# A change to a kernel

A Trainium2 kernel in Tile for eight cores. Each change is traced through the code before it is run; then its result is given, and at the end why.

## The inputs

From the reference program:

~~~python
kernel_name = 'mk_recurrent_d2_jaxref_r4_5bc175'
~~~

The reference program's inputs, by name, type and shape, before any split over the cores:

~~~text
L0_attn_x: bfloat16 [4, 1024, 256]
L0_attn_Wz: bfloat16 [256, 256]
L0_attn_bz: bfloat16 [256]
L0_attn_Wh: bfloat16 [256, 256]
L0_attn_bh: bfloat16 [256]
L0_ffn_gate_weight: bfloat16 [16, 256]
L0_ffn_e_bias: bfloat16 [16]
L0_ffn_gate_proj: bfloat16 [16, 128, 256]
L0_ffn_up_proj: bfloat16 [16, 128, 256]
L0_ffn_down_proj: bfloat16 [16, 256, 128]
L1_attn_theta: bfloat16 [16, 16]
L1_attn_W_c: bfloat16 [256, 256]
L1_attn_b_c: bfloat16 [256]
L1_ffn_router_w: bfloat16 [16, 256]
L1_ffn_correction_bias: bfloat16 [16]
L1_ffn_gate_w: bfloat16 [16, 256, 64]
L1_ffn_up_w: bfloat16 [16, 256, 64]
L1_ffn_down_w: bfloat16 [16, 64, 256]
L1_ffn_shared_gate_w: bfloat16 [512, 256]
L1_ffn_shared_up_w: bfloat16 [512, 256]
L1_ffn_shared_down_w: bfloat16 [256, 512]
~~~

## The kernel

This version passes the check below.

~~~python
from contextlib import ExitStack
import numpy as np
import concourse.bass as bass
from concourse import mybir
from concourse.libnrt import (
    PhysicalAddress,
    get_dma_mask_from_physical,
    logical_to_physical_core_id,
)
from concourse.masks import make_identity
BF = mybir.dt.bfloat16
F32 = mybir.dt.float32
I32 = mybir.dt.int32
ACT = mybir.ActivationFunctionType
OP = mybir.AluOpType
AX = mybir.AxisListType
ENG = mybir.EngineType
MESH = ("core_a", "core_b")
GROUPS = [list(range(8))]
BIG = 3.0e38
TWO_PI = 6.283185307179586
TINY = 1.0e-30
UP_ON_ACT = ((1, 0, 3), (1, 1, 1), (1, 1, 5), (1, 1, 0), (1, 1, 2), (1, 1, 3))
def input_shard_spec():
    return {"L0_attn_x": (MESH, "hbm", None)}
def route(arm, rank):
    node = arm.node_id_4
    lg = arm.logical - arm.logical % 8 + rank
    src = logical_to_physical_core_id(arm.logical % 128, node & 1, trn_type="TRN2")
    dst = logical_to_physical_core_id(lg % 128, node & 1, trn_type="TRN2")
    pa = PhysicalAddress.from_phys(dst, node_id=node)
    return pa, get_dma_mask_from_physical(src, dst)
def kernel(tc, ins, outs):
    nc = tc.nc
    out = outs[0]
    x_d = ins["L0_attn_x"]
    pid = nc.partition_id()
    V, A, G, P, S = nc.vector, nc.scalar, nc.gpsimd, nc.tensor, nc.sync
    masks = np.zeros((8, 17, 2), np.float32)
    for r in range(8):
        for k in range(2):
            masks[r, 2 * (r - 1) + k if r % 2 else 16, k] = 1.0
    mask_d = nc.inline_tensor(masks.reshape(8, 34), name="carry_mask")
    cT_d = nc.dram_tensor("combT_scratch", [3, 16, 256], BF, kind="Internal")
    def flat(name, pat):
        return ins[name][:].rearrange(pat)
    with (
        tc.tile_pool(name="w", bufs=1) as wp,
        tc.tile_pool(name="act", bufs=1) as ap,
        tc.tile_pool(name="rot", bufs=3) as rp,
        tc.tile_pool(name="small", bufs=2) as sp,
        tc.tile_pool(name="ps", bufs=2, space=bass.MemoryType.PSUM) as pp,
        ExitStack() as order,
    ):
        order.enter_context(tc.manual_schedule())
        xt = ap.tile([128, 4, 256], BF, name="xt")
        for hf in range(2):
            (S if hf == 0 else A).dma_start(
                out=xt[:, 2 * hf : 2 * hf + 2, :],
                in_=x_d[0, 256 * hf : 256 * hf + 256, :].rearrange("(t p) c -> p t c", p=128),
            )
        ident = wp.tile([128, 128], BF, name="ident")
        make_identity(nc, ident[:])
        nhalf = wp.tile([128, 2], F32, name="nhalf")
        G.memset(nhalf[:], -0.5)
        junk = wp.tile([128, 512], BF, name="junk")
        V.memset(junk[:], 0.0)
        tiny = wp.tile([128, 1], F32, name="tiny")
        V.memset(tiny[:], TINY)
        warm = wp.tile([128, 1], F32, name="warm")
        A.activation(warm[:], tiny[:], ACT.Sigmoid)
        hall = ap.tile([17, 128], F32, name="hall")
        V.memset(hall[:], 2.0)
        gs = wp.tile([128, 4, 8], F32, name="gs")
        V.memset(gs[:], -BIG)
        top2 = wp.tile([128, 4, 4, 8], F32, name="top2")
        V.memset(top2[:], 2.0e38)
        top4 = wp.tile([128, 4, 2, 8], F32, name="top4")
        V.memset(top4[:], 2.0e38)
        def vec2(name):
            t = wp.tile([128, 2], BF, name=name + "_b")
            with nc.allow_non_contiguous_dma(reason="bias columns"):
                G.dma_start(out=t[:], in_=ins[name][:].rearrange("(k p) -> p k", p=128))
            return t
        def row(name, n):
            t = wp.tile([128, n], BF, name=name + "_r")
            G.dma_start(out=t[:], in_=ins[name][:].unsqueeze(0).to_broadcast([128, n]))
            return t
        gwT = wp.tile([128, 2, 16], BF, name="gwT")
        wzT = wp.tile([128, 2, 256], BF, name="wzT")
        whT = wp.tile([128, 2, 256], BF, name="whT")
        gpT = wp.tile([128, 2, 2048], BF, name="gpT")
        upT = wp.tile([128, 2, 2048], BF, name="upT")
        dnT = wp.tile([128, 1, 4096], BF, name="dnT")
        gp_f = flat("L0_ffn_gate_proj", "e i h -> (e i) h")
        up_f = flat("L0_ffn_up_proj", "e i h -> (e i) h")
        dn_f = flat("L0_ffn_down_proj", "e h i -> (e h) i")
        T_ = S.dma_start_transpose
        def l0_weights(lo, hi, what):
            s, s2 = slice(lo, hi), slice(2 * lo, 2 * hi)
            if "g" in what:
                T_(out=gpT[:, :, s], in_=gp_f[s, :])
                T_(out=upT[:, :, s], in_=up_f[s, :])
            if "d" in what:
                T_(out=dnT[:, :, s2], in_=dn_f[s2, :])
        l0_weights(0, 512, "g")
        T_(out=gwT[:], in_=ins["L0_ffn_gate_weight"][:])
        T_(out=wzT[:], in_=ins["L0_attn_Wz"][:])
        T_(out=whT[:], in_=ins["L0_attn_Wh"][:])
        l0_weights(512, 1024, "g")
        l0_weights(1024, 2048, "g")
        rwT = wp.tile([128, 2, 16], BF, name="rwT")
        sgT = wp.tile([128, 2, 512], BF, name="sgT")
        suT = wp.tile([128, 2, 512], BF, name="suT")
        sdT = wp.tile([128, 4, 256], BF, name="sdT")
        wcT = wp.tile([128, 2, 256], BF, name="wcT")
        gw1 = wp.tile([128, 2, 16, 64], BF, name="gw1")
        uw1 = wp.tile([128, 2, 16, 64], BF, name="uw1")
        dw1 = wp.tile([128, 8, 256], BF, name="dw1")
        eb_r = row("L0_ffn_e_bias", 16)
        bz_b = vec2("L0_attn_bz")
        bh_b = vec2("L0_attn_bh")
        sel16 = wp.tile([16, 16, 128], BF, name="sel16")
        V.tensor_copy(sel16[:], ident[0:16, 0:16].unsqueeze(2).to_broadcast([16, 16, 128]))
        sel64 = wp.tile([16, 16, 64], BF, name="sel64")
        def ln_stats(src, tag, mid=None):
            st = sp.tile([128, 2, 6], F32, name="st" + tag, tag="st")
            mv = sp.tile([128, 2, 2], F32, name="mv" + tag, tag="mv")
            for t in range(2):
                V.bn_stats(out=st[:, t, :], in_=src[:, t, :])
            if mid:
                mid()
            for t in range(2):
                V.bn_aggr(out=mv[:, t, :], in_=st[:, t, :])
            rs = sp.tile([128, 2], F32, name="rs" + tag, tag="rs")
            ve = sp.tile([128, 2], F32, name="ve" + tag, tag="ve")
            V.tensor_scalar(out=ve[:], in0=mv[:, :, 1], scalar1=1e-5, scalar2=None, op0=OP.add)
            G.tensor_tensor(out=rs[:], in0=ve[:], in1=nhalf[:], op=OP.pow)
            return mv, rs
        def ln_apply(src, mv, rs, tag, dve_tiles):
            nm = sp.tile([128, 2], F32, name="nmr" + tag, tag="nmr")
            V.scalar_tensor_tensor(out=nm[:], in0=mv[:, :, 0], scalar=-1.0, in1=rs[:], op0=OP.mult, op1=OP.mult)
            xn = sp.tile([128, 2, 256], BF, name="xn" + tag, tag="xn")
            for t in range(2):
                if t in dve_tiles:
                    V.tensor_scalar(
                        out=xn[:, t, :], in0=src[:, t, :], scalar1=mv[:, t, 0:1], scalar2=rs[:, t : t + 1],
                        op0=OP.subtract, op1=OP.mult,
                    )
                else:
                    A.activation(xn[:, t, :], src[:, t, :], ACT.Identity, bias=nm[:, t : t + 1], scale=rs[:, t : t + 1])
            return xn
        def ln_transpose(xn, dst, hf, tag, eng):
            pt = pp.tile([128, 2, 2, 128], BF, name="pt" + tag, tag="m")
            for t in range(2):
                for k in range(2):
                    P.transpose(out=pt[:, k, t, :], in_=xn[:, t, 128 * k : 128 * k + 128], identity=ident[:])
            (V.tensor_copy if eng == "v" else A.copy)(
                dst[:, :, 256 * hf : 256 * hf + 256], pt[:].rearrange("p k t c -> p k (t c)")
            )
        def router_logits(xnT, wT, t0, nt, layer):
            tg = "L%d%d" % (layer, t0)
            lg = pp.tile([128, nt, 16], F32, name="lg" + tg, tag="m")
            for t in range(nt):
                for k in range(2):
                    c0 = 128 * (t0 + t)
                    P.matmul(lg[:, t, :], lhsT=xnT[:, k, c0 : c0 + 128], rhs=wT[:, k, :], start=k == 0, stop=k == 1)
            sl = sp.tile([128, nt, 16], F32, name="sl" + tg, tag="sl")
            if layer == 0:
                A.activation(sl[:], lg[:], ACT.Sigmoid)
            else:
                A.activation(sl[:], lg[:], ACT.Silu, bias=tiny[:])
            return lg, sl
        def router_pick(lg, sl, bias, t0, nt, layer, mid=None):
            tg = "L%d%d" % (layer, t0)
            def T(shape, nm):
                return sp.tile(shape, F32, name=nm + tg, tag=nm)
            if layer == 0:
                sc = sl
            else:
                sc = T([128, nt, 16], "sc")
                V.tensor_scalar(out=sc[:], in0=lg[:], scalar1=TINY, scalar2=None, op0=OP.add)
                V.reciprocal(out=sc[:], in_=sc[:])
                V.tensor_tensor(out=sc[:], in0=sc[:], in1=sl[:], op=OP.mult)
            sb = T([128, nt, 16], "sb")
            V.tensor_tensor(out=sb[:], in0=sc[:], in1=bias, op=OP.add)
            v = sb[:].rearrange("p t (g a b) -> p (t g) a b", g=4, a=2, b=2)
            hi = T([128, 4 * nt, 2], "hi")
            lo = T([128, 4 * nt, 2], "lo")
            V.tensor_tensor(out=hi[:], in0=v[:, :, :, 0], in1=v[:, :, :, 1], op=OP.max)
            V.tensor_tensor(out=lo[:], in0=v[:, :, :, 0], in1=v[:, :, :, 1], op=OP.min)
            c3 = T([128, 4 * nt, 3], "c3")
            V.tensor_tensor(out=c3[:, :, 0], in0=hi[:, :, 0], in1=hi[:, :, 1], op=OP.add)
            V.tensor_tensor(out=c3[:, :, 1:3], in0=hi[:], in1=lo[:], op=OP.add)
            V.tensor_reduce(
                out=gs[:, 0:nt, 0:4], in_=c3[:].rearrange("p (t g) c -> p t g c", t=nt), axis=AX.X, op=OP.max
            )
            rep = T([128, nt, 8], "rep")
            tmp = T([128, nt, 16], "tmp")
            for t in range(nt):
                V.max(out=top2[:, t, 0, :], in_=gs[:, t, :])
            for t in range(nt):
                V.match_replace(
                    out=rep[:, t, :], in_to_replace=top2[:, t, :, 0:2], in_values=gs[:, t, :], imm_value=BIG
                )
            if mid:
                mid()
            tv = tmp[:].rearrange("p t (g a) -> p t g a", g=4)
            sv = sb[:].rearrange("p t (g a) -> p t g a", g=4)
            if layer == 0:
                gm = T([128, nt, 4], "gm")
                V.tensor_scalar(out=gm[:], in0=rep[:, :, 0:4], scalar1=1.0e38, scalar2=None, op0=OP.is_ge)
                V.tensor_tensor(out=tv, in0=sv, in1=gm[:].unsqueeze(3).to_broadcast([128, nt, 4, 4]), op=OP.mult)
            else:
                off = T([128, nt, 4], "off")
                V.tensor_scalar(
                    out=off[:], in0=rep[:, :, 0:4], scalar1=1.0e38, scalar2=-1.0e37, op0=OP.is_lt, op1=OP.mult
                )
                V.tensor_tensor(out=tv, in0=sv, in1=off[:].unsqueeze(3).to_broadcast([128, nt, 4, 4]), op=OP.add)
            rep4 = T([128, nt, 16], "rep4")
            for t in range(nt):
                V.max(out=top4[:, t, 0, :], in_=tmp[:, t, :])
            for t in range(nt):
                V.match_replace(
                    out=rep4[:, t, :], in_to_replace=top4[:, t, :, 0:4], in_values=tmp[:, t, :], imm_value=BIG
                )
            cmb = sp.tile([128, nt, 16], BF, name="cmb" + tg, tag="cmb")
            if layer == 0:
                V.scalar_tensor_tensor(out=cmb[:], in0=rep4[:], scalar=1.0e38, in1=sc[:], op0=OP.is_ge, op1=OP.mult)
                return cmb, rep4, sc
            return lambda: router_weights(rep4, sc, cmb, nt, T)
        def router_weights(rep4, sc, cmb, nt, T):
            sel = T([128, nt, 16], "sel")
            V.scalar_tensor_tensor(out=sel[:], in0=rep4[:], scalar=1.0e38, in1=sc[:], op0=OP.is_ge, op1=OP.mult)
            den = T([128, nt], "den")
            V.tensor_reduce(out=den[:], in_=sel[:], axis=AX.X, op=OP.add)
            V.tensor_scalar(out=den[:], in0=den[:], scalar1=1e-20, scalar2=None, op0=OP.add)
            V.reciprocal(out=den[:], in_=den[:])
            V.tensor_tensor(out=cmb[:], in0=sel[:], in1=den[:].unsqueeze(2).to_broadcast([128, nt, 16]), op=OP.mult)
            return cmb
        def send_half(cb, i, row=2):
            e = slice(8 * i, 8 * i + 8)
            S.dma_start(out=cb[:, e, :], in_=cT_d[row, e, :].unsqueeze(0).to_broadcast([128, 8, 256]))
        def router_send(cmb, t0, nt, layer, tag):
            tg = "L%d%d" % (layer, t0)
            n = nt * 128
            ctp = pp.tile([16, nt, 128], BF, name="ctp" + tg, tag=tag)
            for t in range(nt):
                P.transpose(out=ctp[:, t, :], in_=cmb[:, t, :], identity=ident[:])
            ct = sp.tile([16, n], BF, name="ct" + tg, tag="ct")
            A.copy(ct[:], ctp[:].rearrange("e t c -> e (t c)"))
            if layer == 0:
                cb = rp.tile([128, 16, 256], BF, name="cb01", tag="cb0", bufs=2)
                A.dma_start(
                    out=cT_d[1:3].rearrange("h e c -> e h c"), in_=ct[:].rearrange("e (h c) -> e h c", h=2)
                )
                l0_weights(0, 1024, "d")
                send_half(cbA, 0, 1)
                l0_weights(1024, 2048, "d")
                T_(out=rwT[:], in_=ins["L1_ffn_router_w"][:])
                T_(out=sgT[:], in_=ins["L1_ffn_shared_gate_w"][:])
                T_(out=suT[:], in_=ins["L1_ffn_shared_up_w"][:])
                T_(out=sdT[:], in_=ins["L1_ffn_shared_down_w"][:])
                T_(out=wcT[:], in_=ins["L1_attn_W_c"][:])
                send_half(cb, 0)
                return ct, cb
            if t0:
                return ct
            S.dma_start(out=cT_d[t0 // 2], in_=ct[:])
            cb = rp.tile([128, 8, 256], BF, name="cb1" + tg, tag="cb1", bufs=2)
            pr = cT_d[t0 // 2].rearrange("(j two) c -> two j c", two=2)
            for i in range(2):
                S.dma_start(out=cb[64 * i : 64 * i + 64], in_=pr[i].unsqueeze(0).to_broadcast([64, 8, 256]))
            return cb
        cbA = rp.tile([128, 16, 256], BF, name="cb00", tag="cb0", bufs=2)
        def cb_spread(j):
            pb = pp.tile([128, 2, 256], F32, name="pb", tag="m")
            for e in range(2):
                P.matmul(pb[:, e, :], lhsT=sel16[:, 2 * j + e, :], rhs=ct0[:, 0:256], start=True, stop=True)
            A.copy(cbA[:, 2 * j : 2 * j + 2, :], pb[:])
        def spread_combine(j):
            pb = pp.tile([128, 2, 256], F32, name="pb1", tag="m")
            for e in range(2):
                q = 2 * j + e
                P.matmul(
                    pb[:, e, :], lhsT=sel64[:, 2 * q : 2 * q + 2, :].rearrange("p a b -> p (a b)"), rhs=ct1[:],
                    start=True, stop=True,
                )
            hw = hws[1, 1, j]
            V.tensor_tensor(out=hw[:], in0=hw[:], in1=pb[:], op=OP.mult)
        xnT = ap.tile([128, 2, 512], BF, name="xnT")
        x1 = ap.tile([128, 4, 256], F32, name="x1")
        xn1T = ap.tile([128, 2, 512], BF, name="xn1T")
        cb1 = [None, None]
        ys = {}
        hws = {}
        gus = {}
        sgs = {}
        def gate_up(L, hf, j):
            gate_mm(L, hf, j)
            gate_act(L, hf, j)
            gate_mul(L, hf, j)
        def gate_mm(L, hf, j, parts=(0, 1)):
            hs = slice(256 * hf, 256 * hf + 256)
            if 0 in parts:
                gus[L, hf, j] = pp.tile([128, 2, 2, 256], F32, name="gu%d" % L, tag="gu")
            gu = gus[L, hf, j]
            for d in parts:
                ws = ((gpT, gw1, sgT), (upT, uw1, suT))[d]
                for e in range(2):
                    for k in range(2):
                        if L == 0:
                            c0 = 128 * (2 * j + e)
                            lhsT = ws[0][:, k, c0 : c0 + 128]
                        elif j < 4:
                            e0 = 4 * j + 2 * e
                            lhsT = ws[1][:, k, e0 : e0 + 2, :].rearrange("p e h -> p (e h)")
                        else:
                            c0 = 256 * (j - 4) + 128 * e
                            lhsT = ws[2][:, k, c0 : c0 + 128]
                        P.matmul(
                            gu[:, d, e, :], lhsT=lhsT, rhs=(xnT if L == 0 else xn1T)[:, k, hs], start=k == 0, stop=k == 1
                        )
        def gate_act(L, hf, j):
            gu = gus[L, hf, j]
            sg = rp.tile([128, 2, 256], BF, name="sg", tag="sg")
            A.activation(sg[:], gu[:, 0], ACT.Silu)
            up = gu[:, 1]
            if (L, hf, j) in UP_ON_ACT:
                up = rp.tile([128, 2, 256], BF, name="up", tag="up")
                A.copy(up[:], gu[:, 1])
            sgs[L, hf, j] = sg, up
        def gate_mul(L, hf, j):
            sg, up = sgs.pop((L, hf, j))
            hw = rp.tile([128, 2, 256], BF, name="hw", tag="hw", bufs=12)
            V.tensor_tensor(out=hw[:], in0=sg[:], in1=up if (L, hf, j) not in UP_ON_ACT else up[:], op=OP.mult)
            hws[L, hf, j] = hw
        def combine(L, hf, j, eng):
            hw = hws[L, hf, j]
            cb = (cb0 if L == 0 else cb1)[hf]
            eng.tensor_tensor(out=hw[:], in0=hw[:], in1=cb[:, 2 * j : 2 * j + 2, :], op=OP.mult)
        def down(L, hf, j, first=False, last=False):
            if first:
                ys[L, hf] = pp.tile([128, 2, 256], F32, name="y%d_%d" % (L, hf), tag="y")
            y, hw = ys[L, hf], hws[L, hf, j]
            for e in range(2):
                if L == 0:
                    rhs = dnT[:, 0, 256 * (2 * j + e) : 256 * (2 * j + e) + 256]
                else:
                    rhs = dw1[:, 2 * j + e, :] if j < 4 else sdT[:, 2 * (j - 4) + e, :]
                for t in range(2):
                    P.matmul(
                        y[:, t, :], lhsT=hw[:, e, 128 * t : 128 * t + 128], rhs=rhs,
                        start=first and e == 0 and t == 0, stop=last and e == 1 and t == 1, skip_group_check=True,
                    )
        def cdown(L, hf, j, first=False, last=False, eng=None):
            combine(L, hf, j, eng or G)
            down(L, hf, j, first, last)
        xh = [xt[:, 0:2, :], xt[:, 2:4, :]]
        wu = pp.tile([128, 2, 512], F32, name="wu", tag="gu")
        def keep_warm(dst, n):
            for _ in range(n):
                P.matmul(dst, lhsT=ident[:], rhs=junk[:], start=True, stop=True)
        keep_warm(wu[:, 0, :], 11)
        stA = ln_stats(xh[0], "a0")
        xns = []
        stB = ln_stats(xh[1], "a1", mid=lambda: xns.append(ln_apply(xh[0], *stA, "a0", (0,))))
        ln_transpose(xns[0], xnT, 0, "a0", "v")
        gate_mm(0, 0, 0)
        ln_transpose(ln_apply(xh[1], *stB, "a1", (0,)), xnT, 1, "a1", "v")
        th_b = wp.tile([128, 2], BF, name="th_b")
        with nc.allow_non_contiguous_dma(reason="theta columns"):
            G.dma_start(
                out=th_b[:],
                in_=ins["L1_attn_theta"][:].rearrange("h d -> (h d)").rearrange("(k p) -> p k", p=128),
            )
        mw = wp.tile([17, 2], F32, name="mw")
        with nc.allow_non_contiguous_dma(reason="mask column"):
            G.dma_start(out=mw[:], in_=mask_d[bass.ds(pid, 1), :].rearrange("o (n k) -> (o n) k", k=2))
        cb_r = row("L1_ffn_correction_bias", 16)
        bc_r = row("L1_attn_b_c", 256)
        ebf = wp.tile([128, 4, 16], F32, name="ebf")
        hbz = wp.tile([128, 2], F32, name="hbz")
        hbh = wp.tile([128, 2], F32, name="hbh")
        bh2 = wp.tile([128, 2], F32, name="bh2")
        t1 = ap.tile([128, 2, 512], F32, name="t1")
        wh2 = wp.tile([128, 2, 256], BF, name="wh2")
        G.tensor_copy(ebf[:], eb_r[:].unsqueeze(1).to_broadcast([128, 4, 16]))
        G.tensor_scalar(out=hbz[:], in0=bz_b[:], scalar1=0.5, scalar2=None, op0=OP.mult)
        G.tensor_scalar(out=hbh[:], in0=bh_b[:], scalar1=0.5, scalar2=None, op0=OP.mult)
        G.tensor_scalar(out=bh2[:], in0=bh_b[:], scalar1=2.0, scalar2=1.0, op0=OP.mult, op1=OP.add)
        V.tensor_scalar(out=wh2[:], in0=whT[:], scalar1=2.0, scalar2=None, op0=OP.mult)
        lg0, sl0 = router_logits(xnT, gwT, 0, 4, 0)
        tt = ap.tile([128, 2, 512], F32, name="tt")
        ts = ap.tile([128, 2, 512], F32, name="ts")
        aa = ap.tile([128, 2, 512], F32, name="aa")
        bb = ap.tile([128, 2, 512], F32, name="bb")
        hh = ap.tile([128, 2, 512], F32, name="hh")
        identf = wp.tile([128, 128], F32, name="identf")
        G.tensor_copy(identf[:], ident[:])
        G.tensor_copy(sel64[:], ident[0:16, 0:16].unsqueeze(2).to_broadcast([16, 16, 64]))
        cbf = wp.tile([128, 2, 16], F32, name="cbf")
        G.tensor_copy(cbf[:], cb_r[:].unsqueeze(1).to_broadcast([128, 2, 16]))
        A.activation(warm[:], tiny[:], ACT.Silu)
        gate_mm(0, 0, 1)
        gate_act(0, 0, 0)
        gate_act(0, 0, 1)
        pres = []
        for hk in range(2):
            cs = slice(128 * hk, 128 * hk + 128)
            kz = pp.tile([128, 512], F32, name="kz%d" % hk, tag="y")
            for k in range(2):
                P.matmul(kz[:], lhsT=wzT[:, k, cs], rhs=xnT[:, k, :], start=k == 0, stop=k == 1)
            pre = pp.tile([128, 512], F32, name="pre%d" % hk, tag="m")
            for k in range(2):
                P.matmul(pre[:], lhsT=wh2[:, k, cs], rhs=xnT[:, k, :], start=k == 0, stop=k == 1)
            A.activation(tt[:, hk, :], kz[:], ACT.Tanh, bias=hbz[:, hk : hk + 1], scale=0.5)
            A.activation(ts[:, hk, :], pre[:], ACT.Tanh, bias=hbh[:, hk : hk + 1], scale=0.25)
            pres.append(pre)
        def gru_up(t, hk):
            G.tensor_scalar(out=t[:, hk, :], in0=(ts if t is ts else tt)[:, hk, :], scalar1=1.0, scalar2=1.0, op0=OP.mult, op1=OP.add)
        def gru_decay(hk):
            G.tensor_scalar(out=aa[:, hk, :], in0=tt[:, hk, :], scalar1=-0.5, scalar2=0.5, op0=OP.mult, op1=OP.add)
        gru_up(t1, 0)
        gru_up(ts, 0)
        gru_decay(0)
        gru_up(ts, 1)
        cmb0, sel0, sc0 = router_pick(lg0, sl0, ebf[:], 0, 4, 0, lambda: gate_mul(0, 0, 0))
        def gru_bits(hk):
            if hk:
                gru_decay(1)
                gru_up(t1, 1)
            V.scalar_tensor_tensor(
                out=ts[:, hk, :], in0=pres[hk][:], scalar=bh2[:, hk : hk + 1], in1=ts[:, hk, :], op0=OP.add, op1=OP.max
            )
            G.tensor_tensor(out=bb[:, hk, :], in0=ts[:, hk, :], in1=t1[:, hk, :], op=OP.mult)
        def gru_scan(hk, dst, init):
            V.tensor_tensor_scan(out=dst[:, hk, :], data0=aa[:, hk, :], data1=bb[:, hk, :], initial=init, op0=OP.mult, op1=OP.add)
        def l1_weights():
            for t, n in ((gw1, "L1_ffn_gate_w"), (uw1, "L1_ffn_up_w")):
                for k in range(2):
                    S.dma_start(out=t[:, k], in_=ins[n][:, 128 * k : 128 * k + 128, :].rearrange("e p h -> p e h"))
            S.dma_start(out=dw1[:], in_=flat("L1_ffn_down_w", "e h c -> (e h) c").rearrange("(j p) c -> p j c", p=128))
        def half_angle(src, shape, nm):
            ni = rp.tile(shape, I32, name="ni" + nm, tag="ni%d" % len(shape), bufs=2)
            V.tensor_scalar(out=ni[:], in0=src, scalar1=1.0 / TWO_PI, scalar2=None, op0=OP.mult)
            rr = rp.tile(shape, F32, name="rr" + nm, tag="rr%d" % len(shape), bufs=2)
            V.scalar_tensor_tensor(out=rr[:], in0=ni[:], scalar=-TWO_PI, in1=src, op0=OP.mult, op1=OP.add)
            return rr
        def sin_sq(rr):
            A.activation(rr[:], rr[:], ACT.Sin, scale=0.5)
            A.activation(rr[:], rr[:], ACT.Square)
        ctn = ap.tile([128, 2], F32, name="ctn")
        ctp_ = ap.tile([128, 2], F32, name="ctp_")
        pT = ap.tile([128, 2, 512], BF, name="pT")
        def cos_theta():
            rr = half_angle(th_b[:], [128, 2], "th")
            sin_sq(rr)
            V.tensor_scalar(out=ctp_[:], in0=rr[:], scalar1=-1.0, scalar2=0.5, op0=OP.mult, op1=OP.add)
            V.tensor_scalar(out=ctn[:], in0=ctp_[:], scalar1=-2.0, scalar2=None, op0=OP.mult)
        def project(rr, hf):
            sin_sq(rr)
            for k in range(2):
                G.tensor_scalar(
                    out=pT[:, k, 256 * hf : 256 * hf + 256], in0=rr[:, k, :], scalar1=ctn[:, k : k + 1],
                    scalar2=ctp_[:, k : k + 1], op0=OP.mult, op1=OP.add,
                )
        hb = ap.tile([128, 2, 512], BF, name="hb")
        hts = [None, None]
        def h_tokens(hf):
            hT = pp.tile([128, 2, 256], BF, name="hT%d" % hf, tag="m")
            for t in range(2):
                for hk in range(2):
                    c0 = 256 * hf + 128 * t
                    P.transpose(out=hT[:, t, 128 * hk : 128 * hk + 128], in_=hb[:, hk, c0 : c0 + 128], identity=ident[:])
            hts[hf] = rp.tile([128, 2, 256], BF, name="hts", tag="hts", bufs=2)
            A.mul(hts[hf][:], hT[:], 0.25)
        def residual0(hf):
            g0 = rp.tile([128, 2, 256], BF, name="gate0", tag="gate0", bufs=2)
            for t in range(2):
                A.activation(g0[:, t, :], ys[0, hf][:, t, :], ACT.Silu, scale=rden[:, 2 * hf + t : 2 * hf + t + 1])
            x1h = x1[:, 2 * hf : 2 * hf + 2, :]
            V.tensor_tensor(out=g0[:], in0=g0[:], in1=hts[hf][:], op=OP.mult)
            V.tensor_tensor(out=x1h, in0=g0[:], in1=xh[hf], op=OP.add)
            return x1h
        hend = ap.tile([128, 2], F32, name="hend")
        hrow = ap.tile([2, 128], F32, name="hrow")
        init = ap.tile([128, 2], F32, name="init")
        pO = ap.tile([128, 2, 512], BF, name="pO")
        vO = ap.tile([128, 4, 256], BF, name="vO")
        xg = ap.tile([128, 7, 4, 256], BF, name="xg")
        rden = ap.tile([128, 4], F32, name="rden")
        gate_mm(0, 0, 2)
        gate_act(0, 0, 2)
        ct0, cbB = router_send(cmb0, 0, 4, 0, "y")
        cb0 = [cbA, cbB]
        gate_mul(0, 0, 1)
        gru_bits(0)
        gru_bits(1)
        gate_mul(0, 0, 2)
        gru_scan(0, hh, 2.0)
        gate_mm(0, 0, 3)
        gate_act(0, 0, 3)
        gate_mul(0, 0, 3)
        gate_up(0, 0, 4)
        gru_scan(1, hh, 2.0)
        V.tensor_copy(hend[:], hh[:, :, 511])
        gate_up(0, 0, 5)
        combine(0, 0, 0, G)
        gate_mm(0, 0, 6)
        cb_spread(4)
        hrow_p = pp.tile([2, 128], F32, name="hrow_p", tag="m")
        P.matmul(hrow_p[:], lhsT=hend[:], rhs=identf[:], start=True, stop=True)
        A.copy(hrow[:], hrow_p[:])
        gate_act(0, 0, 6)
        gate_mul(0, 0, 6)
        down(0, 0, 0, first=True)
        cb_spread(5)
        V.scalar_tensor_tensor(out=sel0[:], in0=sel0[:], scalar=1.0e38, in1=sc0[:], op0=OP.is_ge, op1=OP.mult)
        V.tensor_reduce(out=rden[:], in_=sel0[:], axis=AX.X, op=OP.add)
        combine(0, 0, 1, G)
        for j in range(2, 6):
            combine(0, 0, j, G)
        cos_theta()
        bc_h = wp.tile([128, 2, 256], BF, name="bc_h")
        V.tensor_copy(bc_h[:, 0, :], bc_r[:])
        V.tensor_scalar(out=bc_h[:, 1, :], in0=bc_r[:], scalar1=0.5, scalar2=None, op0=OP.mult)
        with tc.collective(replica_groups=GROUPS, shared_outs=[hall[0:16, :]], sems=1) as cc:
            (recv,) = cc.sems
            inc = cc.remote_dma_broadcast_einops(hall[0:16, :], hrow[:], remote_sem=recv, repeat="R p f -> S (R p) f")
            cc.wait_inc(recv, inc, acquire=[hall[0:16, :]])
        order.close()
        order.enter_context(tc.manual_schedule(engines={ENG.PE, ENG.SP, ENG.Activation}))
        cb_spread(6)
        cb_spread(7)
        down(0, 0, 1)
        V.tensor_scalar(out=rden[:], in0=rden[:], scalar1=1e-20, scalar2=None, op0=OP.add)
        down(0, 0, 2)
        gate_up(0, 0, 7)
        V.reciprocal(out=rden[:], in_=rden[:])
        down(0, 0, 3)
        down(0, 0, 4)
        gate_up(0, 1, 0)
        down(0, 0, 5)
        gate_up(0, 1, 1)
        cdown(0, 0, 6, eng=V)
        init_p = pp.tile([128, 2], F32, name="init_p", tag="m")
        P.matmul(init_p[:], lhsT=hall[:], rhs=mw[:], start=True, stop=True)
        V.tensor_copy(init[:], init_p[:])
        V.tensor_copy(cbB[:, 8, 0:1], init[:, 0:1])
        send_half(cbB, 1)
        l1_weights()
        V.tensor_copy(pO[:, 0, 0:1], init[:, 0:1])
        V.tensor_copy(vO[:, 0, 0:1], init[:, 0:1])
        gru_scan(0, hb, init[:, 0:1])
        gru_scan(1, hb, init[:, 1:2])
        cdown(0, 0, 7, last=True)
        gate_up(0, 1, 2)
        gate_up(0, 1, 3)
        cdown(0, 1, 0, first=True)
        h_tokens(0)
        x1A = residual0(0)
        st = ln_stats(x1A, "b0")
        gate_up(0, 1, 4)
        cdown(0, 1, 1)
        gate_up(0, 1, 5)
        xn = ln_apply(x1A, *st, "b0", (0, 1))
        cdown(0, 1, 2, eng=V)
        h_tokens(1)
        gate_up(0, 1, 6)
        cdown(0, 1, 3)
        cdown(0, 1, 4)
        gate_up(0, 1, 7)
        ln_transpose(xn, xn1T, 0, "b0", "v")
        cdown(0, 1, 5, eng=V)
        lgA, slA = router_logits(xn1T, rwT, 0, 2, 1)
        cdown(0, 1, 6)
        order.close()
        order.enter_context(tc.manual_schedule(engines={ENG.PE, ENG.SP}))
        g1 = ap.tile([128, 4, 256], F32, name="g1")
        bx = ap.tile([128, 4, 256], F32, name="bx")
        def gate1_bias(hf):
            s = slice(2 * hf, 2 * hf + 2)
            G.tensor_tensor(
                out=bx[:, s, :], in0=g1[:, s, :], in1=bc_h[:, hf, :].unsqueeze(1).to_broadcast([128, 2, 256]), op=OP.mult
            )
            G.tensor_tensor(out=bx[:, s, :], in0=bx[:, s, :], in1=x1[:, s, :], op=OP.add)
        def gate1_act():
            A.activation(g1[:, 2:4, :], ys[1, 1][:], ACT.Tanh, scale=0.5)
        def gate1_rest():
            s = slice(2, 4)
            V.scalar_tensor_tensor(
                out=g1[:, s, :], in0=g1[:, s, :], scalar=1.0, in1=ys[1, 1][:], op0=OP.add, op1=OP.mult
            )
            gate1_bias(1)
        vv = ap.tile([128, 4, 256], BF, name="vv")
        def values(kp):
            vp = pp.tile([128, 2, 256], F32, name="vp", tag="m")
            for t in range(2):
                c0 = 256 * kp + 128 * t
                for k in range(2):
                    P.matmul(vp[:, t, :], lhsT=pT[:, k, c0 : c0 + 128], rhs=wcT[:, k, :], start=k == 0, stop=k == 1)
            A.copy(vv[:, 2 * kp : 2 * kp + 2, :], vp[:])
        gate_up(1, 0, 4)
        cdown(0, 1, 7, last=True)
        x1B = residual0(1)
        st = ln_stats(x1B, "b1")
        xn = ln_apply(x1B, *st, "b1", (0, 1))
        gate_up(1, 0, 5)
        gate_up(1, 0, 0)
        down(1, 0, 4, first=True)
        gate_up(1, 0, 1)
        down(1, 0, 5)
        rrA = half_angle(xn1T[:, :, 0:256], [128, 2, 256], "xA")
        weightsA = router_pick(lgA, slA, cbf[:], 0, 2, 1)
        gate_up(1, 0, 2)
        project(rrA, 0)
        order.close()
        order.enter_context(tc.manual_schedule(engines={ENG.PE, ENG.SP, ENG.DVE}))
        gate_mm(1, 0, 3, (0,))
        ln_transpose(xn, xn1T, 1, "b1", "a")
        cmbA = weightsA()
        gate_mm(1, 0, 3, (1,))
        gate_act(1, 0, 3)
        gate_mul(1, 0, 3)
        gate_up(1, 1, 4)
        rrB = half_angle(xn1T[:, :, 256:512], [128, 2, 256], "xB")
        values(0)
        lgB, slB = router_logits(xn1T, rwT, 2, 2, 1)
        cb1[0] = router_send(cmbA, 0, 2, 1, "y")
        order.close()
        order.enter_context(tc.manual_schedule(engines={ENG.PE, ENG.SP}))
        project(rrB, 1)
        gate_up(1, 1, 5)
        cmbB = router_pick(lgB, slB, cbf[:], 2, 2, 1)()
        gate_up(1, 1, 0)
        down(1, 1, 4, first=True)
        gate_up(1, 1, 1)
        down(1, 1, 5)
        gate_up(1, 1, 2)
        order.close()
        order.enter_context(tc.manual_schedule(engines={ENG.PE, ENG.SP, ENG.DVE}))
        for j in range(4):
            combine(1, 0, j, V)
        gate_up(1, 1, 3)
        values(1)
        ct1 = router_send(cmbB, 2, 2, 1, "m")
        down(1, 0, 0)
        down(1, 0, 1)
        order.close()
        order.enter_context(tc.manual_schedule(engines={ENG.PE, ENG.SP, ENG.Activation}))
        with tc.collective(replica_groups=GROUPS, shared_outs=[pO[:], vO[:]], sems=2, alternate_barrier_sems=True) as cc:
            for arm in tc.SwitchCoreId([ENG.Pool], n=256):
                pa, mask = route(arm, (arm.logical % 8) ^ 1)
                cc.remote_dma(
                    pO[:], pT[:], remote_sem=cc.sems[0], pid=pa.pnc, routing_id=pa.rid, dma_engine_mask=mask
                )
                cc.remote_dma(
                    vO[:], vv[:], remote_sem=cc.sems[1], pid=pa.pnc, routing_id=pa.rid, dma_engine_mask=mask
                )
                cc.wait_inc(cc.sems[0], bin(mask).count("1"), acquire=[pO[:]])
                cc.wait_inc(cc.sems[1], bin(mask).count("1"), acquire=[vO[:]])
        down(1, 0, 2)
        spread_combine(0)
        spread_combine(1)
        down(1, 0, 3, last=True)
        A.activation(g1[:, 0:2, :], ys[1, 0][:], ACT.Silu)
        gate1_bias(0)
        A.activation(warm[:], tiny[:], ACT.Exp)
        xo = ap.tile([128, 4, 256], BF, name="xo")
        def scores(qt):
            qs = slice(128 * qt, 128 * qt + 128)
            ss = pp.tile([128, 2, 512], F32, name="ss", tag="gu")
            for i, src in enumerate((pT, pO)):
                for k in range(2):
                    P.matmul(ss[:, i, :], lhsT=pT[:, k, qs], rhs=src[:, k, :], start=k == 0, stop=k == 1)
            nm = sp.tile([128, 1], F32, name="nm", tag="nm")
            V.tensor_reduce(out=nm[:], in_=ss[:].rearrange("p a c -> p (a c)"), axis=AX.X, op=OP.max, negate=True)
            pe = rp.tile([128, 8, 128], BF, name="pe", tag="pe", bufs=2)
            sm = sp.tile([128, 1], F32, name="sm", tag="sm", bufs=4)
            A.activation(
                pe[:].rearrange("p a c -> p (a c)"), ss[:].rearrange("p a c -> p (a c)"), ACT.Exp,
                bias=nm[:], accum_out=sm[:],
            )
            return pe, sm
        def flip(qt, pe, sm, whole=False):
            pt = pp.tile([128, 8, 128], BF, name="ptp", tag="m")
            for kt in range(8):
                P.transpose(out=pt[:, kt, :], in_=pe[:, kt, :], identity=ident[:])
            pts = rp.tile([128, 8, 128], BF, name="pts", tag="pts", bufs=3)
            if whole:
                V.tensor_copy(pts[:], pt[:])
            else:
                V.tensor_copy(pts[:, 0:4, :], pt[:, 0:4, :])
                A.copy(pts[:, 4:8, :], pt[:, 4:8, :])
            ri = sp.tile([128, 1], F32, name="ri", tag="ri", bufs=4)
            if qt < 2:
                V.tensor_scalar(out=sm[:], in0=sm[:], scalar1=0.5, scalar2=None, op0=OP.mult)
            V.reciprocal(out=ri[:], in_=sm[:])
            return pts, ri
        def weigh(qt, pts, ri):
            o = pp.tile([128, 256], F32, name="o", tag="y")
            for kt in range(8):
                P.matmul(o[:], lhsT=pts[:, kt, :], rhs=(vv if kt < 4 else vO)[:, kt % 4, :], start=kt == 0, stop=kt == 7)
            return o
        def tile_scale(qt, o, fl):
            on = rp.tile([128, 256], F32, name="on", tag="on", bufs=2)
            V.scalar_tensor_tensor(out=on[:], in0=o[:], scalar=fl[1][:], in1=g1[:, qt, :], op0=OP.mult, op1=OP.mult)
            return on
        def tile_add(qt, on):
            V.tensor_tensor(out=xo[:, qt, :], in0=on[:], in1=bx[:, qt, :], op=OP.add)
        V.tensor_copy(xg[:, 0, 0, 0:1], pO[:, 0, 0:1])
        order.close()
        order.enter_context(tc.manual_schedule(engines={ENG.PE, ENG.SP, ENG.Activation, ENG.DVE}))
        with tc.collective(replica_groups=GROUPS, shared_outs=[xg[:]], sems=4, alternate_barrier_sems=True) as cc:
            spread_combine(2)
            spread_combine(3)
            s0 = scores(0)
            s1 = scores(1)
            for j in range(4):
                down(1, 1, j, last=j == 3)
            gate1_act()
            f0 = flip(0, *s0)
            gate1_rest()
            s2 = scores(2)
            f1 = flip(1, *s1)
            s3 = scores(3)
            w0 = weigh(0, *f0)
            tile_add(0, tile_scale(0, w0, f0))
            f2 = flip(2, *s2, whole=True)
            w1 = weigh(1, *f1)
            on1 = tile_scale(1, w1, f1)
            f3 = flip(3, *s3)
            tile_add(1, on1)
            for qt, f in ((2, f2), (3, f3)):
                tile_add(qt, tile_scale(qt, weigh(qt, *f), f))
            of = out[:].rearrange("b s c -> (b s) c").rearrange("(r q p) c -> p r q c", r=8, q=4, p=128)
            for qt in range(4):
                (S if qt < 2 else A).dma_start(out=of[:, 0, qt], in_=xo[:, qt, :])
            for arm in tc.SwitchCoreId([ENG.Pool, ENG.SP], n=256):
                rank = arm.logical % 8
                if rank == 0:
                    cc.wait_entry_barrier(synchronizes=[xg[:]])
                    total = 0
                    base = arm.logical
                    for r in range(1, 8):
                        node = arm.node_id_4
                        src = logical_to_physical_core_id((base + r) % 128, node & 1, trn_type="TRN2")
                        dst = logical_to_physical_core_id(base % 128, node & 1, trn_type="TRN2")
                        total += bin(get_dma_mask_from_physical(src, dst)).count("1")
                    for qt in range(4):
                        cc.wait_inc(cc.sems[qt], total, acquire=[xg[:, :, qt, :]])
                        S.dma_start(out=of[:, 1:8, qt], in_=xg[:, :, qt, :])
                else:
                    pa, mask = route(arm, 0)
                    for qt in range(4):
                        cc.remote_dma(
                            xg[:, rank - 1, qt, :], xo[:, qt, :], remote_sem=cc.sems[qt],
                            pid=pa.pnc, routing_id=pa.rid, dma_engine_mask=mask,
                        )
~~~

## The check

Each version is built for the chip and then run in the instruction-level simulator with its race detector on. The run must end, and the outputs must be finite and agree with the reference within bounds. A version can fail by a data race, a semaphore race, a deadlock, NaN or inf, wrong values, a read of memory that it has not written, or a refusal by the build. The simulator fills memory that was never written with NaN and refuses most reads of bytes that still belong to an earlier tile. Tile gives a tile its slot at its first write; tiles of one tag take their slots in the order in which the code first writes them, while other ready work may be reordered; a deadlock over slots is found when the kernel is built.

## Change 1, to the kernel above

~~~diff
--- before.py
+++ after.py
@@ -251,11 +251,11 @@
             A.copy(ct[:], ctp[:].rearrange("e t c -> e (t c)"))
             if layer == 0:
                 cb = rp.tile([128, 16, 256], BF, name="cb01", tag="cb0", bufs=2)
-                A.dma_start(
+                S.dma_start(
                     out=cT_d[1:3].rearrange("h e c -> e h c"), in_=ct[:].rearrange("e (h c) -> e h c", h=2)
                 )
                 l0_weights(0, 1024, "d")
-                send_half(cbA, 0, 1)
+                send_half(cbA, 1, 1)
                 l0_weights(1024, 2048, "d")
                 T_(out=rwT[:], in_=ins["L1_ffn_router_w"][:])
                 T_(out=sgT[:], in_=ins["L1_ffn_shared_gate_w"][:])
@@ -491,8 +491,8 @@
         xg = ap.tile([128, 7, 4, 256], BF, name="xg")
         rden = ap.tile([128, 4], F32, name="rden")
         gate_mm(0, 0, 2)
+        ct0, cbB = router_send(cmb0, 0, 4, 0, "y")
         gate_act(0, 0, 2)
-        ct0, cbB = router_send(cmb0, 0, 4, 0, "y")
         cb0 = [cbA, cbB]
         gate_mul(0, 0, 1)
         gru_bits(0)
@@ -501,21 +501,23 @@
         gru_scan(0, hh, 2.0)
         gate_mm(0, 0, 3)
         gate_act(0, 0, 3)
+        cb_spread(0)
+        cb_spread(1)
         gate_mul(0, 0, 3)
         gate_up(0, 0, 4)
+        cb_spread(2)
+        cb_spread(3)
         gru_scan(1, hh, 2.0)
         V.tensor_copy(hend[:], hh[:, :, 511])
         gate_up(0, 0, 5)
         combine(0, 0, 0, G)
         gate_mm(0, 0, 6)
-        cb_spread(4)
         hrow_p = pp.tile([2, 128], F32, name="hrow_p", tag="m")
         P.matmul(hrow_p[:], lhsT=hend[:], rhs=identf[:], start=True, stop=True)
         A.copy(hrow[:], hrow_p[:])
         gate_act(0, 0, 6)
         gate_mul(0, 0, 6)
         down(0, 0, 0, first=True)
-        cb_spread(5)
         V.scalar_tensor_tensor(out=sel0[:], in0=sel0[:], scalar=1.0e38, in1=sc0[:], op0=OP.is_ge, op1=OP.mult)
         V.tensor_reduce(out=rden[:], in_=sel0[:], axis=AX.X, op=OP.add)
         combine(0, 0, 1, G)
@@ -531,8 +533,6 @@
             cc.wait_inc(recv, inc, acquire=[hall[0:16, :]])
         order.close()
         order.enter_context(tc.manual_schedule(engines={ENG.PE, ENG.SP, ENG.Activation}))
-        cb_spread(6)
-        cb_spread(7)
         down(0, 0, 1)
         V.tensor_scalar(out=rden[:], in0=rden[:], scalar1=1e-20, scalar2=None, op0=OP.add)
         down(0, 0, 2)
~~~

### Trace

1. The hunks in order.
   - `router_send`, layer 0: the write of `cT_d[1:3]` goes from the Activation queue to SP. The DMA into `cbA` now covers index 1 (experts 8..15) in place of 0 (experts 0..7).
   - `router_send(cmb0, ...)` moves ahead of `gate_act(0, 0, 2)`.
   - `cb_spread(0..3)` are added around `gate_mul(0, 0, 3)` and `gate_up(0, 0, 4)` (PSUM tag "m", `cbA`). `cb_spread(4)` and `(5)` go.
   - `cb_spread(6)` and `(7)` go from the second section.

2. Is every byte of `cbA` still written once? `send_half` uses `e = slice(8 * i, 8 * i + 8)`, so i=1 gives 8:16 of `cT_d[1]`. Row 1 is h=0, tokens 0..255. `cb_spread(j)` copies to `2 * j : 2 * j + 2`: j=0 writes 0:2, j=1 writes 2:4, j=3 writes 6:8. Its rhs is `ct0[:, 0:256]`, the same tokens. The two sets meet at 8 with no gap or overlap.

3. Are readers placed after writers? `combine(0, 0, 0, G)` reads 0:2, whose writer `cb_spread(0)` is printed earlier, after `gate_act(0, 0, 3)`. `combine` j=1..3 read 2:8, also spread earlier. j=4 and 5 read 8:12, j=6 and 7 read 12:16; their writer is the `send_half` inside `router_send`, issued earlier in program order. `ct0` is bound before `cb_spread(0)` runs, and `cb0` before the first combine.

4. Can SP read `cT_d` before its own write lands? Both DMAs are now on one queue, and the Trainium skill's DMA page says two DMAs through the same engine are not ordered; only the completion semaphore orders them. The write covers `cT_d[1:3]`, the reads cover rows 1 and 2 of the same handle, so Tile's tracked read-after-write makes a wait on the DMA's completion. Tile keeps DMA processors apart from the issuing engine, so queue order does not stand in for that wait.

5. Does SP's new wait on `ct` close a cycle? SP stops at the write until `A.copy(ct)`; that needs the transposes of `cmb0`, which need the V router chain, `lg0`, and `gwT`. `gwT` and the "g" transposes sit earlier on SP. Nothing in that chain needs `dnT` or the later transposes. `down(0, 0, 0)`, the first user of `dnT`, comes later on PE.

6. Order on Activation: now the `ct` copy, then `gate_act(0, 0, 2)`. PE has `gate_mm(0, 0, 2)` first, in the "gu" slot of gu0; gu0 is freed by `gate_mul(0, 0, 0)`, inside `router_pick` before `cmb0` ends. The copy needs no result of `gate_act(0, 0, 2)`. `ctp` takes tag "y" after kz0 and kz1 and needs kz0's Tanh, earlier on Activation.

7. Tag "m", two slots. Order: pre0, pre1, pb(0), pb(1), pb(2), pb(3), hrow_p, then init_p. pb(0) and pb(1) need pre0 and pre1 freed by `gru_bits(0)` and `gru_bits(1)` on V, which wait on G's early `gru_up` work and no later PE item. pb(2) and pb(3) need the copies of pb(0) and pb(1), ahead on Activation. hrow_p takes pb(2)'s slot; init_p takes pb(3)'s, already copied.

8. Does PE, held at pb(0), block something V needs? V up to `gru_bits(1)` uses `pres`, `ts`, `gate_mul(0, 0, 1)`, all produced earlier. Then `gate_mul(0, 0, 3)` needs gu3, whose matmuls precede pb(0). gu4 needs gu2 freed by `gate_mul(0, 0, 2)`; gu5 needs `gate_mul(0, 0, 3)`; gu6 needs `gate_mul(0, 0, 4)`. Each V item lies before its need, so no loop forms.

9. G and the collective: `combine(0, 0, 4)` and `(5)` now wait on an SP DMA. SP before it holds the `cT_d` write and "d" transposes, none waiting on G's collective. The later transposes still precede the collective in program order, so Tile's ordering of transposes against remote sends keeps its direction.

10. Legality and slots: pb is 2 KiB, one bank, written by two 256-column matmuls on disjoint columns, each start and stop; as neither accumulates later, the bit clear is harmless. The Activation copy reads PSUM and writes bf16 SBUF. Tag "cb0" has two slots, first written cbA then cbB as before. SP issues an uncast bf16 copy, legal for HWDGE.

11. Forecast: the riskiest new access is SP's read of `cT_d[1]` behind its own write; the tracked dependency on the same `cT_d` rows closes it. The expert halves swap consistently and no slot cycle shows, so a pass is expected.

Verdict before the run: it passes the check (chance of passing: 91 in 100).

### Result

The version passed the check.

## Why change 1 passed

A near version read memory that it had not written, or went out of bounds:

~~~text
concourse.bass_interp.WorkerFailure: Worker process crashed during simulation: 1 (exit code 1), 2 (exit code 1), 3 (exit code 1), 4 (exit code 1), 5 (exit code 1), 6 (exit code 1), 7 (exit code 1), 8 (exit code 1)
Worker 1 raised RuntimeError: Attempt to read data for sbuf tensor cb00_174 (id: 35) accessed memory that's uninitialized
(The other workers' errors are in this exception's `raised`, and on stderr.)
~~~

From that version to this one:

~~~diff
--- before.py
+++ after.py
@@ -256,5 +256,5 @@
                 )
                 l0_weights(0, 1024, "d")
-                send_half(cbA, 0, 1)
+                send_half(cbA, 1, 1)
                 l0_weights(1024, 2048, "d")
                 T_(out=rwT[:], in_=ins["L1_ffn_router_w"][:])
~~~

`cbA` holds 16 expert rows, and two kinds of line fill it. `send_half(cbA, 1, 1)` writes `slice(8 * i, 8 * i + 8)`, rows 8 to 15, from `cT_d[1]`. `cb_spread(0)` to `cb_spread(3)` write `2 * j : 2 * j + 2`, rows 0 to 7, for the same 256 tokens. Together they cover every row once, and each write precedes its reader in program order, so Tile makes `combine` wait.

The easiest break was to swap the spreads without the DMA's index. The near version had `send_half(cbA, 0, 1)`: rows 0 to 7 had two writers, rows 8 to 15 none. Its message names `cb00`, the name of `cbA`, as uninitialized. The first such read is likely `combine(0, 0, 4, G)`, rows 8 and 9; the message names no rows. The one-argument edit supplies them and the run passes.

In the kernel before the change, index 0 was safe because `cb_spread(4)` to `cb_spread(7)` filled rows 8 to 15.

The deciding rule, that every byte `combine` reads here must have been written, is the checker's and the message's; the row arithmetic is the code's. The SP write and reads of `cT_d` need a completion wait between them, since the Trainium skill's DMA page says one queue does not order them; Tile's tracked dependency supplies it.

The trace in hindsight. The forecast was right. Step 2 decided it: 8:16 from `send_half` and 0:8 from the four spreads meet without a gap. Step 3 added that each writer is printed before its reader. The result settles for the simulator that the slot order in steps 6 to 8 builds and that SP's wait on `ct` in step 5 closes no cycle. Step 4 rests on Tile's tracking of DRAM accesses and step 9 on its serializing of transposes against remote sends; neither mechanism appears in the kernel's own lines. The detector found nothing there, and behaviour on a chip is not run.

To carry over. When a buffer is filled partly by a DMA and partly by computed copies and the two shares are exchanged, add up the index ranges of both writers and check that they cover each range read later, with every writer ahead of its reader.
